# A change to a kernel

A Trainium2 kernel in raw Bass. Each change is traced through the code before it is run; then its result is given, and at the end why.

## The inputs

From the reference program:

~~~python
kernel_name = 'mk_seq_preln_d1_jaxref_r4_0068f0'
~~~

The reference program's inputs, by name, type and shape:

~~~text
L0_attn_x_in: float32 [4, 2048, 256]
L0_attn_W_in: float32 [256, 512]
L0_attn_W_x: float32 [256, 288]
L0_attn_W_dt: float32 [256, 256]
L0_attn_b_dt: float32 [256]
L0_attn_A_log: float32 [256, 16]
L0_attn_D_param: float32 [256]
L0_attn_W_out: float32 [256, 256]
L0_attn_ln_g: float32 [256]
L0_attn_ln_b: float32 [256]
L0_ffn_W_r: float32 [256, 256]
L0_ffn_W_k: float32 [256, 256]
L0_ffn_W_v: float32 [256, 256]
L0_ffn_mu_r: float32 [256]
L0_ffn_mu_k: float32 [256]
~~~

## The kernel

This version passes the check below. Parts that the changes do not touch are left out, as marked.

~~~python
from contextlib import ExitStack
import concourse.bass as bass
from concourse import mybir
P = 128
BATCH, LEN, D = 4, 2048, 256
NS = 16
LC = 512
TB = LC // P
KH = D // P
CPB = LEN // LC
NT = BATCH * CPB
EPS = 1e-5
GN = 4
GROUPS = NS // GN
BG = 2
X_RING = 4
H_RING = 8
DA_BANKS = 4
B_LEAD, C_LAG, Y_LAG = 2, 3, 5
F32 = mybir.dt.float32
ALU = mybir.AluOpType
ACT = mybir.ActivationFunctionType
POOL_COLS = [n for n in range(NS) if n % 2 == 1]
VEC_COLS = [n for n in range(NS) if n % 2 == 0]
POOL_TURN = dict(rs1=0, xb=6, rs2=8, rs3=13)
ACT_TURN = dict(norm1=1, xnT0=3, xnT1=4, x0=6, x1=7, bc=8, dt0=9, dt1=10, softplus=10, z0=11, z1=12,
                k0=2, k1=3, square=3, r0=4, r1=5, sigmoid=5, silu=5, res_copy=0,
                norm2=10, norm3=14, hT0=15, hT1=15, mix_prev=15)
VEC_TURN = dict(mix_k=0, mix_r=1, nm1=1, gate_y=5, gate_z=5, res0=7, res1=8, stats2=8, nm2=9, gv0=8, gv1=9,
                out=10, log1p=11, relu=11, delta=12, u=13, gain=12, x2=12, stats3=13, nm3=14, hT_prev=14, stats1=15)
PE_TURN = dict(k0=1, k1=2, r0=3, r1=4, xnT0=2, xnT1=3, wo0=6, wo1=7, x0=5, x1=6, bc=7, dt0=8, dt1=9, z0=10, z1=11,
               v0=7, v1=8, hT0=14, hT1=15)
def made(cols, n):
    return sum(c <= n for c in cols)
def need(eng, sem, count):
    if not (isinstance(count, int) and count <= 0):
        eng.wait_ge(sem, count)
def mamba_rwkv_layer(nc, x_in, W_in, W_x, W_dt, b_dt, A_log, D_param, W_out, ln_g, ln_b,
                     W_r, W_k, W_v, mu_r, mu_k, out):
    x_v = x_in.rearrange("b (c j p) d -> (b c) p j d", p=P, j=TB)
    out_v = out.rearrange("b (c j p) d -> (b c) p j d", p=P, j=TB)
    bc_dram = nc.dram_tensor("bc_rows_dram", (NT, 2 * NS, LC), F32).ap()
    def halves(w):
        return w.rearrange("(k p) n -> p k n", p=P)
    def column(v):
        return v.rearrange("(k p) -> p k", p=P)
    with ExitStack() as ctx:
        def sb(name, *shape):
            return ctx.enter_context(nc.sbuf_tensor(name, list(shape), F32))
        def ps(name, *shape):
            return ctx.enter_context(nc.psum_tensor(name, list(shape), F32))
        def sem(name):
            return ctx.enter_context(nc.semaphore(name))
# ... lines 54 to 57 left out
        w_out = sb("w_out", P, KH, D)
        w_rT = sb("w_rT", P, KH, D)
        w_kT = sb("w_kT", P, KH, D)
        w_vT = sb("w_vT", P, KH, D)
# ... lines 62 to 92 left out
        hg = sb("hg", P, H_RING, KH, LC)
# ... lines 94 to 96 left out
        gated = sb("gated", P, KH, LC)
        res = sb("res", P, TB, D)
# ... lines 99 to 106 left out
        hT = sb("hT", P, KH, LC + 1)
        xr = sb("xr", P, KH, LC)
        xk = sb("xk", P, KH, LC)
        kact = sb("kact", P, KH, LC)
        r_out = sb("r_out", P, TB, D)
        W_LOADS = 12
        wx_raw = c_ring[:, 0, 0:1, :].rearrange("p a (k n) -> p (a k) n", k=KH)
        wdt_raw = c_ring[:, 0, 1:2, :].rearrange("p a (k n) -> p (a k) n", k=KH)
        wxT = c_ring[:, 0, 2:3, :].rearrange("p a (k n) -> p (a k) n", k=KH)
        raw = [hg[:, m, 0:1, :].rearrange("p a (k n) -> p (a k) n", k=KH) for m in range(3)]
        y_ps = ps("y_ps", P, KH, LC)
        da_ps = ps("da_ps", P, DA_BANKS, LC)
        pre_ps = ps("pre_ps", P, LC)
        post_ps = ps("post_ps", P, LC)
        START_BANKS = [da_ps[:, m, :] for m in range(DA_BANKS)] + [y_ps[:, m, :] for m in range(KH)]
        post_tok = post_ps[:, :].rearrange("p (s d) -> p s d", d=D)
        names = """w_in_loaded w_dt_loaded w_loaded ident0 ident_done flags0 flags_done half_done a_exped a_set omu_set
            dve_waited sp_waited setup_pe setup_ev ln1_done
            x_loaded xres_loaded bc_stored out_stored
            ln1_stat ln1_mv ln1_ve ln1_rs ln1_nm xn_done pre_ready pre_read bc_rows_done
            abs_done exp_done ln_done nc_done rl_done delta_done u_done
            keep_set scan_done carry_saved da_ready dbx_vec dbx_pool g_ready y_added
            y_read gated_done z_done post_ready post_read res_set xb_done
            ln2_stat ln2_mv ln2_ve ln2_rs ln2_nm res_normed ln2_g x2_done
            ln3_stat ln3_mv ln3_ve ln3_rs ln3_nm hn_done prev_done mixed_prev mixed_k mixed_r
            kact_done sig_done ffn_done""".split()
        s = {name: sem(name) for name in names}
        b_loaded = [sem(f"b_loaded{g}") for g in range(GROUPS)]
        c_loaded = [sem(f"c_loaded{g}") for g in range(GROUPS)]
        block = ctx.enter_context(nc.Block())
        PRE = ["xnT0", "xnT1", "x0", "x1", "bc", "dt0", "dt1", "z0", "z1"]
        POST = ["k0", "k1", "r0", "r1", "wo0", "wo1", "v0", "v1", "hT0", "hT1"]
        POST_A = ["wo0", "wo1", "hT0", "hT1"]
        POST_B = ["k0", "k1", "r0", "r1", "v0", "v1"]
        def pre_count(i, unit):
            return len(PRE) * i + PRE.index(unit) + 1
        def post_count(t, unit):
            if isinstance(t, int) and t == 1:
                return POST_A.index(unit) + 1
            if isinstance(t, int) and t == NT + 1:
                return len(POST_A) + len(POST) * (NT - 1) + POST_B.index(unit) + 1
            return len(POST) * (t - 2) + len(POST_A) + POST.index(unit) + 1
        def bank(t, unit):
            if isinstance(t, int) and t == -1:
                return START_BANKS[PRE.index(unit) % len(START_BANKS)]
            return pre_ps
        def steps(eng, step):
            step(-1, 1, pre=True)
            step(0, 0, pre=True, scan=True)
            step(1, 1, pre=True, scan=True, mid=True)
            with eng.Fori(0, (NT - 4) // 2) as pair:
                step(2 * pair + 2, 0, pre=True, scan=True, mid=True, end=True)
                step(2 * pair + 3, 1, pre=True, scan=True, mid=True, end=True)
            step(NT - 2, 0, pre=True, scan=True, mid=True, end=True)
            step(NT - 1, 1, scan=True, mid=True, end=True)
            step(NT, 0, mid=True, end=True)
            step(NT + 1, 1, end=True)
        def column_at(t, par, n, scan, pre, mid):
            if n >= NS:
                return (t + 1, 1 - par, n - NS) if pre else None
            if n < 0:
                return (t - 1, 1 - par, n + NS) if mid else None
            return (t, par, n) if scan else None
        def b_of(n):
            return b_ring[:, n // GN % BG, n % GN:n % GN + 1, :].to_broadcast([P, KH, LC])
        def flat(a):
            return a[:, :, :].rearrange("p k l -> p (k l)")
        def c_of(n):
            return c_ring[:, n // GN % BG, n % GN:n % GN + 1, :].to_broadcast([P, KH, LC])
        @block.sync
        def _(sp):
# ... lines 178 to 188 left out
            for dst, src in loads:
                sp.dma_start(dst, src).then_inc(s["w_loaded"], 16)
            def arrived(sem, count):
                need(sp, sem, count)
                sp.sem_inc(s["sp_waited"], 1)
            def slot_before(i, g):
                return (i, g - BG) if g >= BG else (i - 1, g + BG)
            def load_b(i, g, first=False):
                if not first:
                    before, at = slot_before(i, g)
                    last = GN * at + GN - 1
                    arrived(s["dbx_vec"], len(VEC_COLS) * before + made(VEC_COLS, last))
                    arrived(s["dbx_pool"], len(POOL_COLS) * before + made(POOL_COLS, last))
                sp.dma_start(b_ring[:, g % BG, :, :],
                             bc_dram[i, GN * g:GN * g + GN, :].partition_broadcast(P)).then_inc(b_loaded[g], 16)
            def load_c(i, g, first=False):
                if not first:
                    before, at = slot_before(i, g)
                    arrived(s["g_ready"], NS * before + GN * at + GN)
                sp.dma_start(c_ring[:, g % BG, :, :],
                             bc_dram[i, NS + GN * g:NS + GN * g + GN, :].partition_broadcast(P)).then_inc(c_loaded[g], 16)
            def step(t, par, pre=False, scan=False, mid=False, end=False):
                start = isinstance(t, int) and t == -1
                if mid:
                    arrived(s["ffn_done"], t - 2)
                    arrived(s["x2_done"], t - 1)
                    sp.dma_start(xres[:, 1 - par, :, :], x_v[t - 1]).then_inc(s["xres_loaded"], 16)
                if scan:
                    if not (isinstance(t, int) and t == 0):
                        load_c(t, 1)
                if pre and not (isinstance(t, int) and t == NT - 2):
                    arrived(s["xn_done"], t + 2)
                    sp.dma_start(x_tok[:, :, :], x_v[t + 2]).then_inc(s["x_loaded"], 16)
                if scan:
                    load_b(t, 2)
                    load_c(t, 2)
                    load_b(t, 3)
                if pre:
                    arrived(s["bc_rows_done"], t + 2)
                    sp.dma_start(bc_dram[t + 1], bc_rows[:, :]).then_inc(s["bc_stored"], 16)
                if end:
                    arrived(s["ffn_done"], t - 1)
                    sp.dma_start(out_v[t - 2], r_out[:, :, :]).then_inc(s["out_stored"], 16)
                if scan:
                    load_c(t, 3)
                if pre:
                    arrived(s["bc_stored"], 16 * (t + 2))
                    if start:
                        arrived(s["setup_ev"], 2)
                    load_b(t + 1, 0, start)
                    load_c(t + 1, 0, start)
                    load_b(t + 1, 1, start)
                    if start:
                        load_c(0, 1, True)
            steps(sp, step)
            sp.wait_ge(s["out_stored"], 16 * NT)
        @block.gpsimd
        def _(pool):
# ... lines 247 to 252 left out
            def rsqrt(rs, ln, count):
                need(pool, s[ln + "_ve"], count)
                pool.tensor_tensor(rs[:, :], rs[:, :], neg_half[:, :], ALU.pow).then_inc(s[ln + "_rs"], 1)
            def times_b(i, ip, n):
                need(pool, b_loaded[n // GN], 16 * (i + 1))
                need(pool, s["u_done"], i + 1)
                need(pool, s["scan_done"], KH * (NS * i + n - X_RING + 1))
                pool.tensor_tensor(dbx[:, n % X_RING, :, :], u[:, ip, :, :], b_of(n),
                                   ALU.mult).then_inc(s["dbx_pool"], 1)
            def times_c(i, n):
                need(pool, c_loaded[n // GN], 16 * (i + 1))
                if isinstance(i, int) and i == 0 and n == 0:
                    pool.wait_ge(s["w_loaded"], 16 * W_LOADS)
                need(pool, s["carry_saved"], NS * i + n + 1)
                pool.tensor_tensor(hg[:, n % H_RING, :, :], hg[:, n % H_RING, :, :], c_of(n),
                                   ALU.mult).then_inc(s["g_ready"], 1)
            def step(t, par, pre=False, scan=False, mid=False, end=False):
                nxt = 1 - par
                for n in range(NS):
                    ahead = column_at(t, par, n + B_LEAD, scan, pre, mid)
                    if ahead and ahead[2] in POOL_COLS:
                        times_b(*ahead)
                    behind = column_at(t, par, n - C_LAG, scan, pre, mid)
                    if behind:
                        times_c(behind[0], behind[2])
                    if pre and n == POOL_TURN["rs1"]:
                        rsqrt(rs1, "ln1", t + 2)
                    if mid and n == POOL_TURN["xb"]:
                        need(pool, s["xres_loaded"], 16 * t)
                        pool.tensor_tensor(xres[:, nxt, :, :], xres[:, nxt, :, :],
                                           b_all[:, :].unsqueeze(1).to_broadcast([P, TB, D]),
                                           ALU.add).then_inc(s["xb_done"], 1)
                    if mid and n == POOL_TURN["rs2"]:
                        rsqrt(rs2, "ln2", t)
                    if mid and n == POOL_TURN["rs3"]:
                        rsqrt(rs3, "ln3", t)
            steps(pool, step)
        @block.scalar
        def _(act):
            act.wait_ge(s["flags_done"], 3)
            act.activation(ln_of_1[:, :], notfirst[:, 0:1], ACT.Ln, scale=0.0, bias=1.0).then_inc(s["ln1_done"], 1)
            def norm(dst, src, rs, nm, done):
                for j in range(TB):
                    last = act.activation(dst[:, j, :], src[:, j, :], ACT.Identity,
                                          scale=rs[:, j:j + 1], bias=nm[:, j:j + 1])
                last.then_inc(s[done], 1)
            def exps(i, ip, n):
                need(act, s["delta_done"], i + 1)
                if isinstance(i, int) and i == 0 and n == 0:
                    act.wait_ge(s["pre_read"], len(PRE))
                for h in range(KH):
                    need(act, s["scan_done"], KH * (NS * i + n) + h - DA_BANKS + 1)
                    act.activation(da_ps[:, (KH * n + h) % DA_BANKS, :], delta[:, ip, h, :], ACT.Exp,
                                   scale=a_neg[:, h, n:n + 1]).then_inc(s["da_ready"], 1)
            def step(t, par, pre=False, scan=False, mid=False, end=False):
                nxt = 1 - par
                def from_pre(unit, dst):
                    need(act, s["pre_ready"], pre_count(t + 1, unit))
                    act.activation(dst, bank(t, unit)[:, :], ACT.Copy).then_inc(s["pre_read"], 1)
                def relu_k(m):
                    need(act, s["post_ready"], post_count(t, f"k{m}"))
                    act.activation(kact[:, m, :], post_ps[:, :], ACT.Relu).then_inc(s["post_read"], 1)
                def raw_r(v):
                    need(act, s["out_stored"], 16 * (t - 2))
                    need(act, s["post_ready"], post_count(t, f"r{v}"))
                    act.activation(r_out[:, 2 * v:2 * v + 2, :], post_tok, ACT.Copy).then_inc(s["post_read"], 1)
                def softplus_in(m):
                    need(act, s["pre_ready"], pre_count(t + 1, f"dt{m}"))
                    v = bank(t, f"dt{m}")
                    act.activation(abs_v[:, m, :], v[:, :], ACT.Abs, bias=bdt[:, m:m + 1]).then_inc(s["abs_done"], 1)
                    act.activation(relu_v[:, m, :], v[:, :], ACT.Relu, bias=bdt[:, m:m + 1]).then_inc(s["pre_read"], 1)
                def at(stage):
                    return n == ACT_TURN[stage]
                for n in range(NS):
# ... lines 327 to 329 left out
                    if mid and at("res_copy"):
                        need(act, s["post_ready"], post_count(t - 1, "hT1") if not isinstance(t, int) or t > 1 else 0)
                        act.activation(res[:, :, :], xn_tok[:, nxt, :, :], ACT.Copy).then_inc(s["res_set"], 1)
                    if pre and at("norm1"):
                        need(act, s["ln1_nm"], t + 2)
# ... lines 335 to 338 left out
                            act.activation(one_e[:, 0, 0:KH * NS], a_neg[:, :, :].rearrange("p k n -> p (k n)"),
                                           ACT.Exp).then_inc(s["a_exped"], 1)
                    for m in range(2):
                        if end and at(f"k{m}"):
                            relu_k(m)
                    if end and at("square"):
                        need(act, s["post_read"], post_count(t, "k1"))
                        act.activation(kact[:, :, :], kact[:, :, :], ACT.Square).then_inc(s["kact_done"], 1)
                    for m in range(2):
                        if pre and at(f"xnT{m}"):
                            from_pre(f"xnT{m}", xnT[:, m, :])
                        if end and at(f"r{m}"):
                            raw_r(m)
                    if end and at("sigmoid"):
                        need(act, s["post_read"], post_count(t, "r1"))
                        act.activation(r_out[:, :, :], r_out[:, :, :], ACT.Sigmoid).then_inc(s["sig_done"], 1)
                    if scan and at("silu"):
                        need(act, s["pre_read"], pre_count(t, "z1"))
                        act.activation(zs[:, par, :, :], zs[:, par, :, :], ACT.Silu).then_inc(s["z_done"], 1)
                    for m in range(2):
                        if pre and at(f"x{m}"):
                            need(act, s["gated_done"], t)
                            from_pre(f"x{m}", xT[:, nxt, m, :])
                    if pre and at("bc"):
                        need(act, s["pre_ready"], pre_count(t + 1, "bc"))
                        need(act, s["bc_stored"], 16 * (t + 1))
                        act.activation(bc_rows[:, :], bank(t, "bc")[0:2 * NS, :], ACT.Copy).then_inc(s["pre_read"], 1)
                        need(act, s["pre_read"], pre_count(t + 1, "bc"))
                        act.sem_inc(s["bc_rows_done"], 1)
# ... lines 368 to 384 left out
                    if mid and at("norm3"):
                        need(act, s["ln3_nm"], t)
                        need(act, s["ln2_g"], t)
                        norm(res, xres[:, nxt, :, :], rs3, nm3, "hn_done")
                    for m in range(2):
                        if mid and at(f"hT{m}"):
                            need(act, s["prev_done"], t)
                            need(act, s["post_ready"], post_count(t, f"hT{m}"))
                            act.activation(hT[:, m, 1:LC + 1], post_ps[:, :], ACT.Copy).then_inc(s["post_read"], 1)
                    if mid and at("mix_prev"):
                        need(act, s["post_read"], post_count(t, "hT1"))
                        for k in range(KH):
                            act.activation(xr[:, k, :], hT[:, k, 0:LC], ACT.Copy, scale=omr[:, k:k + 1])
                            last = act.activation(xk[:, k, :], hT[:, k, 0:LC], ACT.Copy, scale=omk[:, k:k + 1])
                        last.then_inc(s["mixed_prev"], 1)
            steps(act, step)
        @block.vector
        def _(dve):
            dve.memset(notfirst[:, :], 1.0).then_inc(s["flags0"], 1)
            dve.wait_ge(s["flags0"], 1)
            dve.memset(notfirst[:, 0:NT:CPB], 0.0).then_inc(s["flags_done"], 1)
            dve.memset(carry[:, :, :], 0.0).then_inc(s["flags_done"], 1)
            dve.memset(hT[:, :, LC:LC + 1], 0.0).then_inc(s["flags_done"], 1)
            def turned_weight(m, dst):
                dve.wait_ge(s["setup_pe"], m + 1)
                dve.tensor_copy(dst, (pre_ps, post_ps)[m % 2][:, :].rearrange("p (k n) -> p k n", k=KH)).then_inc(s["setup_ev"], 1)
            def small_constants():
                dve.wait_ge(s["a_exped"], 1)
                dve.tensor_scalar(a_neg[:, :, :].rearrange("p k n -> p (k n)"), one_e[:, 0, 0:KH * NS], -1.0, None,
                                  ALU.mult).then_inc(s["a_set"], 1)
                dve.wait_ge(s["w_loaded"], 16 * W_LOADS)
                dve.tensor_scalar(omr[:, :], mur[:, :], -1.0, 1.0, ALU.mult, ALU.add).then_inc(s["omu_set"], 1)
                dve.tensor_scalar(omk[:, :], muk[:, :], -1.0, 1.0, ALU.mult, ALU.add).then_inc(s["omu_set"], 1)
            def stats(src, st, mv, rs, ln, count):
                for j in range(TB):
                    last = dve.bn_stats(st[:, j, :], src[:, j, :])
                last.then_inc(s[ln + "_stat"], 1)
                need(dve, s[ln + "_stat"], count)
                dve.sem_inc(s["dve_waited"], 1)
                for j in range(TB):
                    last = dve.bn_aggr(mv[:, j, :], st[:, j, :])
                last.then_inc(s[ln + "_mv"], 1)
                need(dve, s[ln + "_mv"], count)
                dve.tensor_scalar(rs[:, :], mv[:, :, 1], EPS, None, ALU.add).then_inc(s[ln + "_ve"], 1)
            def neg_mean(mv, rs, nm, ln, count):
                need(dve, s[ln + "_rs"], count)
                dve.scalar_tensor_tensor(nm[:, :], mv[:, :, 0], -1.0, rs[:, :], ALU.mult,
                                         ALU.mult).then_inc(s[ln + "_nm"], 1)
            def times_b(i, ip, n):
                need(dve, b_loaded[n // GN], 16 * (i + 1))
                need(dve, s["u_done"], i + 1)
                need(dve, s["scan_done"], KH * (NS * i + n - X_RING + 1))
                dve.tensor_tensor(dbx[:, n % X_RING, :, :], u[:, ip, :, :], b_of(n),
                                  ALU.mult).then_inc(s["dbx_vec"], 1)
            def scans(t, n):
                cols, sem_of = (VEC_COLS, "dbx_vec") if n in VEC_COLS else (POOL_COLS, "dbx_pool")
                need(dve, s[sem_of], len(cols) * t + made(cols, n))
                need(dve, s["carry_saved"], NS * (t - 1) + n + 1)
                need(dve, s["y_added"], NS * t + n - H_RING + 1)
                for h in range(KH):
                    need(dve, s["da_ready"], KH * (NS * t + n) + h + 1)
                    dve.tensor_tensor_scan(hg[:, n % H_RING, h, :], da_ps[:, (KH * n + h) % DA_BANKS, :],
                                           dbx[:, n % X_RING, h, :], carry[:, n, h:h + 1],
                                           ALU.mult, ALU.add).then_inc(s["scan_done"], 1)
            def keep_carries(t, par, n):
                need(dve, s["scan_done"], KH * (NS * t + n + 1))
                slot = (n - 1) % H_RING
                dve.tensor_scalar(carry[:, n - 1:n + 1, :], hg[:, slot:slot + 2, :, LC - 1], keep[:, par:par + 1], None,
                                  ALU.mult).then_inc(s["carry_saved"], 2)
            def step(t, par, pre=False, scan=False, mid=False, end=False):
                nxt = 1 - par
                def residual(v):
                    need(dve, s["post_ready"], post_count(t, f"wo{v}"))
                    need(dve, s["res_set"], t)
                    dve.tensor_tensor(res[:, 2 * v:2 * v + 2, :], post_tok, res[:, 2 * v:2 * v + 2, :],
                                      ALU.add).then_inc(s["post_read"], 1)
                def gate_v(v):
                    need(dve, s["sig_done"], t - 1)
                    need(dve, s["post_ready"], post_count(t, f"v{v}"))
                    dve.tensor_tensor(r_out[:, 2 * v:2 * v + 2, :], r_out[:, 2 * v:2 * v + 2, :], post_tok,
                                      ALU.mult).then_inc(s["post_read"], 1)
                def at(stage):
                    return n == VEC_TURN[stage]
                for n in range(NS):
                    ahead = column_at(t, par, n + 1, scan, pre, mid)
                    if ahead and ahead[2] in VEC_COLS:
                        times_b(*ahead)
# ... lines 472 to 475 left out
                    if n == 0 and scan and not (isinstance(t, int) and t == NT - 1):
                        dve.tensor_copy(keep[:, par:par + 1], notfirst[:, bass.ds(t + 1, 1)]).then_inc(s["keep_set"], 1)
                        need(dve, s["keep_set"], t + 1)
                        dve.sem_inc(s["dve_waited"], 1)
                    if scan and n > 0 and n % 2 == 0:
                        keep_carries(t, par, n - 1)
                    for mix, mu, stage, sums in ((xk, muk, "mix_k", "mixed_k"), (xr, mur, "mix_r", "mixed_r")):
                        if end and at(stage):
                            need(dve, s["mixed_prev"], t - 1)
                            for k in range(KH):
                                last = dve.scalar_tensor_tensor(mix[:, k, :], hT[:, k, 1:LC + 1], mu[:, k:k + 1],
                                                                mix[:, k, :], ALU.mult, ALU.add)
                            last.then_inc(s[sums], 1)
                    if isinstance(t, int) and t == -1 and n == 0:
# ... lines 490 to 497 left out
                    if mid and at("gate_y"):
                        need(dve, s["y_added"], NS * t)
                        for h in range(KH):
                            last = dve.scalar_tensor_tensor(gated[:, h, :], xT[:, nxt, h, :], d_par[:, h:h + 1],
                                                            y_ps[:, h, :], ALU.mult, ALU.add)
                        last.then_inc(s["y_read"], 1)
                    if mid and at("gate_z"):
                        need(dve, s["y_read"], t)
                        need(dve, s["z_done"], t)
                        dve.tensor_tensor(gated[:, :, :], gated[:, :, :], zs[:, nxt, :, :],
                                          ALU.mult).then_inc(s["gated_done"], 1)
                    for v in range(2):
                        if mid and at(f"res{v}"):
                            residual(v)
                    if mid and at("stats2"):
                        need(dve, s["post_read"], post_count(t, "wo1"))
                        stats(res, st2, mv2, rs2, "ln2", t)
                    for v in range(2):
                        if end and at(f"gv{v}"):
                            gate_v(v)
                    if mid and at("nm2"):
                        neg_mean(mv2, rs2, nm2, "ln2", t)
                    if end and at("out"):
                        need(dve, s["post_read"], post_count(t, "v1"))
                        dve.tensor_tensor(r_out[:, :, :], r_out[:, :, :], xres[:, par, :, :],
                                          ALU.add).then_inc(s["ffn_done"], 1)
                    if pre and at("log1p"):
                        need(dve, s["ln_done"], t + 2)
                        dve.scalar_tensor_tensor(flat(one_e), flat(one_e), 1.0, flat(abs_v), ALU.subtract,
                                                 ALU.subtract).then_inc(s["nc_done"], 1)
# ... lines 528 to 532 left out
                    if pre and at("delta"):
                        need(dve, s["rl_done"], t + 2)
                        dve.tensor_tensor(delta[:, nxt, :, :], relu_v[:, :, :], ln_v[:, :, :],
                                          ALU.add).then_inc(s["delta_done"], 1)
                    if pre and at("u"):
                        need(dve, s["delta_done"], t + 2)
                        dve.tensor_tensor(u[:, nxt, :, :], delta[:, nxt, :, :], xT[:, nxt, :, :],
                                          ALU.mult).then_inc(s["u_done"], 1)
                        if isinstance(t, int) and t == -1:
                            for m, w in enumerate((w_rT, w_kT, w_vT)):
                                turned_weight(2 + m, w[:, :, :])
                    if mid and at("gain"):
                        need(dve, s["res_normed"], t)
                        dve.tensor_tensor(res[:, :, :], res[:, :, :], g_all[:, :].unsqueeze(1).to_broadcast([P, TB, D]),
                                          ALU.mult).then_inc(s["ln2_g"], 1)
                    if mid and at("x2"):
                        need(dve, s["xb_done"], t)
                        need(dve, s["ln2_g"], t)
                        dve.tensor_tensor(xres[:, nxt, :, :], xres[:, nxt, :, :], res[:, :, :],
                                          ALU.add).then_inc(s["x2_done"], 1)
                    if mid and at("stats3"):
                        need(dve, s["x2_done"], t)
# ... lines 555 to 557 left out
                    if mid and at("hT_prev"):
                        need(dve, s["mixed_k"], t - 1)
                        need(dve, s["mixed_r"], t - 1)
                        dve.tensor_scalar(hT[:, :, 0], hT[:, :, LC], notfirst[:, bass.ds(t - 1, 1)], None,
                                          ALU.mult).then_inc(s["prev_done"], 1)
                    if pre and at("stats1") and not (isinstance(t, int) and t == NT - 2):
                        need(dve, s["x_loaded"], 16 * (t + 3))
# ... lines 565 to 567 left out
        def _(pe):
            pe.wait_ge(s["ident_done"], 1)
            def turn_weight(m, src):
                dst = (pre_ps, post_ps)[m % 2]
                for k in range(KH):
                    for c in range(KH):
                        last = pe.transpose(dst[:, c * D + k * P:c * D + k * P + P], src[:, k, c * P:(c + 1) * P],
                                            ident[:, :])
                last.then_inc(s["setup_pe"], 1)
            pe.wait_ge(s["w_dt_loaded"], 32)
            turn_weight(0, wx_raw)
            pe.wait_ge(s["setup_ev"], 1)
            for m in range(KH):
                for k in range(KH):
# ... lines 582 to 584 left out
            def turn_ffn_weights():
                pe.wait_ge(s["w_loaded"], 16 * W_LOADS)
                for m, src in enumerate(raw):
                    pe.wait_ge(s["setup_ev"], 1 + m)
                    turn_weight(2 + m, src)
            def add_up(i, n):
                need(pe, s["g_ready"], NS * i + n + 1)
                if n == 0:
                    need(pe, s["y_read"], i)
                for h in range(KH):
                    last = pe.matmul(y_ps[:, h, :], ident[:, :], hg[:, n % H_RING, h, :],
                                     start=n == 0, stop=n == NS - 1)
                last.then_inc(s["y_added"], 1)
            def project(out, w, x, cols):
                for k in range(KH):
                    last = pe.matmul(out, w[:, k, cols], x[:, k, :], start=k == 0, stop=k == KH - 1)
                return last
            def by_token(v, xT_, w):
                for b in range(2):
                    for k in range(KH):
                        last = pe.matmul(post_tok[:, b, :], xT_[:, k, (2 * v + b) * P:(2 * v + b + 1) * P], w[:, k, :],
                                         start=k == 0, stop=k == KH - 1)
                return last
            def turned(bank, src, k):
                for j in range(TB):
                    last = pe.transpose(bank[:, j * P:(j + 1) * P], src[:, j, k * P:(k + 1) * P], ident[:, :])
                return last
            def step(t, par, pre=False, scan=False, mid=False, end=False):
                nxt = 1 - par
                i = t + 1
                def pre_unit(unit):
# ... lines 616 to 623 left out
                    elif unit in ("x0", "x1"):
                        need(pe, s["pre_read"], pre_count(i, "xnT1"))
                        if start:
                            pe.wait_ge(s["w_in_loaded"], 16)
                        last = project(out[:, :], w_in, xnT, cols)
                    elif unit in ("z0", "z1"):
                        last = project(out[:, :], w_in, xnT, slice(D + m * P, D + (m + 1) * P))
                    elif unit == "bc":
                        need(pe, s["pre_read"], pre_count(i, "x1"))
                        if start:
                            pe.wait_ge(s["w_loaded"], 16 * W_LOADS)
                        last = project(out[0:2 * NS, :], w_bc, xT[:, nxt, :, :], slice(0, 2 * NS))
                    else:
                        if start:
                            pe.wait_ge(s["setup_ev"], 2)
                        last = project(out[:, :], w_dtx, xT[:, nxt, :, :], cols)
                    last.then_inc(s["pre_ready"], 1)
                def post_unit(unit):
                    need(pe, s["post_read"], post_count(t, unit) - 1)
                    m = int(unit[-1])
                    cols = slice(m * P, (m + 1) * P)
                    if unit[:2] == "wo":
                        need(pe, s["gated_done"], t)
                        last = by_token(m, gated, w_out)
                    elif unit[:2] == "hT":
                        need(pe, s["hn_done"], t)
                        last = turned(post_ps, res, m)
                    elif unit[0] == "k":
                        need(pe, s["mixed_k"], t - 1)
                        last = project(post_ps[:, :], w_kT, xk, cols)
                    elif unit[0] == "r":
                        need(pe, s["mixed_r"], t - 1)
                        last = by_token(m, xr, w_rT)
                    else:
                        need(pe, s["kact_done"], t - 1)
                        last = by_token(m, kact, w_vT)
                    last.then_inc(s["post_ready"], 1)
                for n in range(NS):
                    for unit in PRE + POST:
                        if n == PE_TURN[unit]:
                            if unit in PRE and pre:
                                pre_unit(unit)
                            if (unit in POST_A and mid) or (unit in POST_B and end):
                                post_unit(unit)
                    if isinstance(t, int) and t == -1 and n == PE_TURN["z1"]:
                        turn_ffn_weights()
                        pe.wait_ge(s["setup_ev"], 5)
                    behind = column_at(t, par, n - Y_LAG, scan, pre, mid)
                    if behind:
                        add_up(behind[0], behind[2])
            steps(pe, step)
_INS = ["L0_attn_x_in", "L0_attn_W_in", "L0_attn_W_x", "L0_attn_W_dt", "L0_attn_b_dt", "L0_attn_A_log",
        "L0_attn_D_param", "L0_attn_W_out", "L0_attn_ln_g", "L0_attn_ln_b", "L0_ffn_W_r", "L0_ffn_W_k",
        "L0_ffn_W_v", "L0_ffn_mu_r", "L0_ffn_mu_k"]
_OUT = ((BATCH, LEN, D), "float32")
def kernel(**inputs):
# ... lines 680 to 685 left out
    for name in _INS:
        a = _np.ascontiguousarray(inputs[name])
        arrays[f"in_{name}_dram"] = a
        args.append(nc.dram_tensor(f"in_{name}_dram", a.shape, _mybir.dt.from_np(a.dtype), kind="ExternalInput").ap())
    shape, dtype = _OUT
    args.append(nc.dram_tensor("out_0_dram", shape, _mybir.dt.from_np(_np.dtype(dtype)), kind="ExternalOutput").ap())
# ... lines 692 to 695 left out
~~~

## The check

Each version is built for the chip and then run in the instruction-level simulator with its race detector on. The run must end, and the outputs must be finite and agree with the reference within bounds. A version can fail by a data race, a semaphore race, a deadlock, NaN or inf, wrong values, a read of memory that it has not written, or a refusal by the build. The simulator fills memory that was never written with NaN and refuses most reads of bytes that still belong to an earlier tile.

## Change 1, to the kernel above

~~~diff
--- before.py
+++ after.py
@@ -17,6 +17,7 @@
 H_RING = 8
 DA_BANKS = 4
 B_LEAD, C_LAG, Y_LAG = 2, 3, 5
+LAST_VEC_C = [8, 10, 12, 14, 15]
 F32 = mybir.dt.float32
 ALU = mybir.AluOpType
 ACT = mybir.ActivationFunctionType
@@ -119,14 +120,13 @@
         pre_ps = ps("pre_ps", P, LC)
         post_ps = ps("post_ps", P, LC)
         START_BANKS = [da_ps[:, m, :] for m in range(DA_BANKS)] + [y_ps[:, m, :] for m in range(KH)]
-        post_tok = post_ps[:, :].rearrange("p (s d) -> p s d", d=D)
         names = """w_in_loaded w_dt_loaded w_loaded ident0 ident_done flags0 flags_done half_done a_exped a_set omu_set
             dve_waited sp_waited setup_pe setup_ev ln1_done
             x_loaded xres_loaded bc_stored out_stored
             ln1_stat ln1_mv ln1_ve ln1_rs ln1_nm xn_done pre_ready pre_read bc_rows_done
             abs_done exp_done ln_done nc_done rl_done delta_done u_done
-            keep_set scan_done carry_saved da_ready dbx_vec dbx_pool g_ready y_added
-            y_read gated_done z_done post_ready post_read res_set xb_done
+            keep_set scan_done carry_saved da_ready dbx_vec dbx_pool g_ready g_last_ready y_added
+            y_read gated_done z_done post_ready post_read tail_read0 tail_read1 res_set xb_done
             ln2_stat ln2_mv ln2_ve ln2_rs ln2_nm res_normed ln2_g x2_done
             ln3_stat ln3_mv ln3_ve ln3_rs ln3_nm hn_done prev_done mixed_prev mixed_k mixed_r
             kact_done sig_done ffn_done""".split()
@@ -134,10 +134,10 @@
         b_loaded = [sem(f"b_loaded{g}") for g in range(GROUPS)]
         c_loaded = [sem(f"c_loaded{g}") for g in range(GROUPS)]
         block = ctx.enter_context(nc.Block())
-        PRE = ["xnT0", "xnT1", "x0", "x1", "bc", "dt0", "dt1", "z0", "z1"]
-        POST = ["k0", "k1", "r0", "r1", "wo0", "wo1", "v0", "v1", "hT0", "hT1"]
-        POST_A = ["wo0", "wo1", "hT0", "hT1"]
-        POST_B = ["k0", "k1", "r0", "r1", "v0", "v1"]
+        PRE = sorted(["xnT0", "xnT1", "x0", "x1", "bc", "dt0", "dt1", "z0", "z1"], key=PE_TURN.get)
+        POST = sorted(["k0", "k1", "r0", "r1", "wo0", "wo1", "v0", "v1", "hT0", "hT1"], key=PE_TURN.get)
+        POST_A = [unit for unit in POST if unit[:2] in ("wo", "hT")]
+        POST_B = [unit for unit in POST if unit not in POST_A]
         def pre_count(i, unit):
             return len(PRE) * i + PRE.index(unit) + 1
         def post_count(t, unit):
@@ -150,6 +150,27 @@
             if isinstance(t, int) and t == -1:
                 return START_BANKS[PRE.index(unit) % len(START_BANKS)]
             return pre_ps
+        def post_bank(t, unit):
+            at = tail_index(t, unit)
+            return post_ps if at is None else (pre_ps, post_ps)[at % 2]
+        def tail_index(t, unit):
+            if isinstance(t, int) and t >= NT:
+                return post_count(t, unit) - post_count(NT, POST[0])
+        def read_sem(t, unit):
+            at = tail_index(t, unit)
+            return s["post_read"] if at is None else s[f"tail_read{at % 2}"]
+        def need_read(eng, t, unit, before=0):
+            at = tail_index(t, unit)
+            if at is None:
+                need(eng, s["post_read"], post_count(t, unit) - before)
+            elif at < before:
+                need(eng, s["post_read"], post_count(t, unit) - before)
+            else:
+                need(eng, s[f"tail_read{(at - before) % 2}"], (at - before) // 2 + 1)
+        def by_block(b):
+            return b[:, :].rearrange("p (s d) -> p s d", d=D)
+        def vec_c(i, n):
+            return isinstance(i, int) and i == NT - 1 and n in LAST_VEC_C
         def steps(eng, step):
             step(-1, 1, pre=True)
             step(0, 0, pre=True, scan=True)
@@ -204,7 +225,12 @@
             def load_c(i, g, first=False):
                 if not first:
                     before, at = slot_before(i, g)
-                    arrived(s["g_ready"], NS * before + GN * at + GN)
+                    columns = GN * at + GN
+                    if isinstance(i, int) and before == NT - 1:
+                        on_vec = made(LAST_VEC_C, columns - 1)
+                        columns -= on_vec
+                        arrived(s["g_last_ready"], on_vec)
+                    arrived(s["g_ready"], NS * before + columns)
                 sp.dma_start(c_ring[:, g % BG, :, :],
                              bc_dram[i, NS + GN * g:NS + GN * g + GN, :].partition_broadcast(P)).then_inc(c_loaded[g], 16)
             def step(t, par, pre=False, scan=False, mid=False, end=False):
@@ -273,7 +299,7 @@
                     if ahead and ahead[2] in POOL_COLS:
                         times_b(*ahead)
                     behind = column_at(t, par, n - C_LAG, scan, pre, mid)
-                    if behind:
+                    if behind and not vec_c(behind[0], behind[2]):
                         times_c(behind[0], behind[2])
                     if pre and n == POOL_TURN["rs1"]:
                         rsqrt(rs1, "ln1", t + 2)
@@ -311,11 +337,13 @@
                     act.activation(dst, bank(t, unit)[:, :], ACT.Copy).then_inc(s["pre_read"], 1)
                 def relu_k(m):
                     need(act, s["post_ready"], post_count(t, f"k{m}"))
-                    act.activation(kact[:, m, :], post_ps[:, :], ACT.Relu).then_inc(s["post_read"], 1)
+                    act.activation(kact[:, m, :], post_bank(t, f"k{m}")[:, :],
+                                   ACT.Relu).then_inc(read_sem(t, f"k{m}"), 1)
                 def raw_r(v):
                     need(act, s["out_stored"], 16 * (t - 2))
                     need(act, s["post_ready"], post_count(t, f"r{v}"))
-                    act.activation(r_out[:, 2 * v:2 * v + 2, :], post_tok, ACT.Copy).then_inc(s["post_read"], 1)
+                    act.activation(r_out[:, 2 * v:2 * v + 2, :], by_block(post_bank(t, f"r{v}")),
+                                   ACT.Copy).then_inc(read_sem(t, f"r{v}"), 1)
                 def softplus_in(m):
                     need(act, s["pre_ready"], pre_count(t + 1, f"dt{m}"))
                     v = bank(t, f"dt{m}")
@@ -342,7 +370,8 @@
                         if end and at(f"k{m}"):
                             relu_k(m)
                     if end and at("square"):
-                        need(act, s["post_read"], post_count(t, "k1"))
+                        need_read(act, t, "k0")
+                        need_read(act, t, "k1")
                         act.activation(kact[:, :, :], kact[:, :, :], ACT.Square).then_inc(s["kact_done"], 1)
                     for m in range(2):
                         if pre and at(f"xnT{m}"):
@@ -350,10 +379,11 @@
                         if end and at(f"r{m}"):
                             raw_r(m)
                     if end and at("sigmoid"):
-                        need(act, s["post_read"], post_count(t, "r1"))
+                        need_read(act, t, "r0")
+                        need_read(act, t, "r1")
                         act.activation(r_out[:, :, :], r_out[:, :, :], ACT.Sigmoid).then_inc(s["sig_done"], 1)
                     if scan and at("silu"):
-                        need(act, s["pre_read"], pre_count(t, "z1"))
+                        need(act, s["pre_read"], pre_count(t, PRE[-1]))
                         act.activation(zs[:, par, :, :], zs[:, par, :, :], ACT.Silu).then_inc(s["z_done"], 1)
                     for m in range(2):
                         if pre and at(f"x{m}"):
@@ -390,9 +420,11 @@
                         if mid and at(f"hT{m}"):
                             need(act, s["prev_done"], t)
                             need(act, s["post_ready"], post_count(t, f"hT{m}"))
-                            act.activation(hT[:, m, 1:LC + 1], post_ps[:, :], ACT.Copy).then_inc(s["post_read"], 1)
+                            act.activation(hT[:, m, 1:LC + 1], post_bank(t, f"hT{m}")[:, :],
+                                           ACT.Copy).then_inc(read_sem(t, f"hT{m}"), 1)
                     if mid and at("mix_prev"):
-                        need(act, s["post_read"], post_count(t, "hT1"))
+                        need_read(act, t, "hT0")
+                        need_read(act, t, "hT1")
                         for k in range(KH):
                             act.activation(xr[:, k, :], hT[:, k, 0:LC], ACT.Copy, scale=omr[:, k:k + 1])
                             last = act.activation(xk[:, k, :], hT[:, k, 0:LC], ACT.Copy, scale=omk[:, k:k + 1])
@@ -446,6 +478,11 @@
                     dve.tensor_tensor_scan(hg[:, n % H_RING, h, :], da_ps[:, (KH * n + h) % DA_BANKS, :],
                                            dbx[:, n % X_RING, h, :], carry[:, n, h:h + 1],
                                            ALU.mult, ALU.add).then_inc(s["scan_done"], 1)
+            def times_c(i, n):
+                need(dve, c_loaded[n // GN], 16 * (i + 1))
+                need(dve, s["carry_saved"], NS * i + n + 1)
+                dve.tensor_tensor(hg[:, n % H_RING, :, :], hg[:, n % H_RING, :, :], c_of(n),
+                                  ALU.mult).then_inc(s["g_last_ready"], 1)
             def keep_carries(t, par, n):
                 need(dve, s["scan_done"], KH * (NS * t + n + 1))
                 slot = (n - 1) % H_RING
@@ -456,13 +493,13 @@
                 def residual(v):
                     need(dve, s["post_ready"], post_count(t, f"wo{v}"))
                     need(dve, s["res_set"], t)
-                    dve.tensor_tensor(res[:, 2 * v:2 * v + 2, :], post_tok, res[:, 2 * v:2 * v + 2, :],
-                                      ALU.add).then_inc(s["post_read"], 1)
+                    dve.tensor_tensor(res[:, 2 * v:2 * v + 2, :], by_block(post_bank(t, f"wo{v}")),
+                                      res[:, 2 * v:2 * v + 2, :], ALU.add).then_inc(read_sem(t, f"wo{v}"), 1)
                 def gate_v(v):
                     need(dve, s["sig_done"], t - 1)
                     need(dve, s["post_ready"], post_count(t, f"v{v}"))
-                    dve.tensor_tensor(r_out[:, 2 * v:2 * v + 2, :], r_out[:, 2 * v:2 * v + 2, :], post_tok,
-                                      ALU.mult).then_inc(s["post_read"], 1)
+                    dve.tensor_tensor(r_out[:, 2 * v:2 * v + 2, :], r_out[:, 2 * v:2 * v + 2, :],
+                                      by_block(post_bank(t, f"v{v}")), ALU.mult).then_inc(read_sem(t, f"v{v}"), 1)
                 def at(stage):
                     return n == VEC_TURN[stage]
                 for n in range(NS):
@@ -479,6 +516,9 @@
                         dve.sem_inc(s["dve_waited"], 1)
                     if scan and n > 0 and n % 2 == 0:
                         keep_carries(t, par, n - 1)
+                    behind = column_at(t, par, n - C_LAG, scan, pre, mid)
+                    if behind and vec_c(behind[0], behind[2]):
+                        times_c(behind[0], behind[2])
                     for mix, mu, stage, sums in ((xk, muk, "mix_k", "mixed_k"), (xr, mur, "mix_r", "mixed_r")):
                         if end and at(stage):
                             need(dve, s["mixed_prev"], t - 1)
@@ -510,7 +550,8 @@
                         if mid and at(f"res{v}"):
                             residual(v)
                     if mid and at("stats2"):
-                        need(dve, s["post_read"], post_count(t, "wo1"))
+                        need_read(dve, t, "wo0")
+                        need_read(dve, t, "wo1")
                         stats(res, st2, mv2, rs2, "ln2", t)
                     for v in range(2):
                         if end and at(f"gv{v}"):
@@ -518,7 +559,8 @@
                     if mid and at("nm2"):
                         neg_mean(mv2, rs2, nm2, "ln2", t)
                     if end and at("out"):
-                        need(dve, s["post_read"], post_count(t, "v1"))
+                        need_read(dve, t, "v0")
+                        need_read(dve, t, "v1")
                         dve.tensor_tensor(r_out[:, :, :], r_out[:, :, :], xres[:, par, :, :],
                                           ALU.add).then_inc(s["ffn_done"], 1)
                     if pre and at("log1p"):
@@ -588,7 +630,11 @@
                     pe.wait_ge(s["setup_ev"], 1 + m)
                     turn_weight(2 + m, src)
             def add_up(i, n):
-                need(pe, s["g_ready"], NS * i + n + 1)
+                if isinstance(i, int) and i == NT - 1:
+                    need(pe, s["g_last_ready"], made(LAST_VEC_C, n))
+                    need(pe, s["g_ready"], NS * i + n + 1 - made(LAST_VEC_C, n))
+                else:
+                    need(pe, s["g_ready"], NS * i + n + 1)
                 if n == 0:
                     need(pe, s["y_read"], i)
                 for h in range(KH):
@@ -599,10 +645,10 @@
                 for k in range(KH):
                     last = pe.matmul(out, w[:, k, cols], x[:, k, :], start=k == 0, stop=k == KH - 1)
                 return last
-            def by_token(v, xT_, w):
+            def by_token(out, v, xT_, w):
                 for b in range(2):
                     for k in range(KH):
-                        last = pe.matmul(post_tok[:, b, :], xT_[:, k, (2 * v + b) * P:(2 * v + b + 1) * P], w[:, k, :],
+                        last = pe.matmul(by_block(out)[:, b, :], xT_[:, k, (2 * v + b) * P:(2 * v + b + 1) * P], w[:, k, :],
                                          start=k == 0, stop=k == KH - 1)
                 return last
             def turned(bank, src, k):
@@ -639,24 +685,28 @@
                         last = project(out[:, :], w_dtx, xT[:, nxt, :, :], cols)
                     last.then_inc(s["pre_ready"], 1)
                 def post_unit(unit):
-                    need(pe, s["post_read"], post_count(t, unit) - 1)
+                    if tail_index(t, unit) == 0:
+                        pe.wait_ge(s["pre_read"], len(PRE) * NT)
+                    else:
+                        need_read(pe, t, unit, before=1 if tail_index(t, unit) is None else 2)
                     m = int(unit[-1])
                     cols = slice(m * P, (m + 1) * P)
+                    out = post_bank(t, unit)
                     if unit[:2] == "wo":
                         need(pe, s["gated_done"], t)
-                        last = by_token(m, gated, w_out)
+                        last = by_token(out, m, gated, w_out)
                     elif unit[:2] == "hT":
                         need(pe, s["hn_done"], t)
-                        last = turned(post_ps, res, m)
+                        last = turned(out, res, m)
                     elif unit[0] == "k":
                         need(pe, s["mixed_k"], t - 1)
-                        last = project(post_ps[:, :], w_kT, xk, cols)
+                        last = project(out[:, :], w_kT, xk, cols)
                     elif unit[0] == "r":
                         need(pe, s["mixed_r"], t - 1)
-                        last = by_token(m, xr, w_rT)
+                        last = by_token(out, m, xr, w_rT)
                     else:
                         need(pe, s["kact_done"], t - 1)
-                        last = by_token(m, kact, w_vT)
+                        last = by_token(out, m, kact, w_vT)
                     last.then_inc(s["post_ready"], 1)
                 for n in range(NS):
                     for unit in PRE + POST:
~~~

### Trace

1. Diff, hunk by hunk.
 - Adds `LAST_VEC_C = [8, 10, 12, 14, 15]`.
 - Drops `post_tok`; adds semaphores `g_last_ready`, `tail_read0`, `tail_read1`.
 - `PRE`, `POST`, `POST_A`, `POST_B` are built by sorting on `PE_TURN`.
 - Adds `post_bank`, `tail_index`, `read_sem`, `need_read`, `by_block`, `vec_c`.
 - SP `load_c` splits its wait between `g_ready` and `g_last_ready`.
 - Pool skips `times_c` for `vec_c` columns.
 - ACT `relu_k`, `raw_r`, `hT` copies and the waits before square, sigmoid, mix_prev use the new bank and semaphores; silu uses `PRE[-1]`.
 - DVE gains `times_c` on `hg` and `c_ring`; `residual`, `gate_v`, stats2 and out use the new bank and semaphores.
 - PE `add_up` waits on both g semaphores; `by_token` takes `out`; `post_unit` picks its bank and wait.

2. Sorted lists. `PE_TURN` gives PRE turns 2,3,5,6,7,8,9,10,11, so PRE keeps its order and `PRE[-1]` is z1. POST turns are k 1,2, r 3,4, wo 6,7, v 7,8, hT 14,15. wo1 and v0 tie at 7, and Python's stable sort keeps wo1 first. PE issues in `for unit in PRE + POST`, so wo1 precedes v0 there too. POST_A and POST_B come out as before, and every count is unchanged.

3. Tail indices. NT = 16. `post_count(16,"k0")` = 10*14+4+1 = 145, so step 16 covers indices 0 (k0) to 9 (hT1). Step 17: 4+10*15+1 = 155 for k0, index 10, and v1 is 15. Steps 16 and 17 are called with plain ints outside `Fori`; inside it `t` is symbolic and `tail_index` returns None. The two indexings join without a gap.

4. Is `pre_ps` free when tail unit 0 writes it? `pe.wait_ge(s["pre_read"], len(PRE) * NT)` asks for 144. PRE runs in steps -1 to 14, sixteen steps of nine readings, hence exactly 144. Every reading of `pre_ps` has completed by then; step -1 used `START_BANKS`. Lines with some of the z readings are left out, but z1 was already counted by silu's wait, so the total is consistent.

5. Is `post_ps` free when unit 1 (k1) writes it? `at < before` (1 < 2) gives `post_read >= 146 - 2 = 144`. Step 1 gives 4 readings and steps 2 to 15 give 140, total 144. All old readings are covered, and the wait can be met, since no tail reading is included.

6. Units 2 onward. Unit 2 (r0, `pre_ps`) waits `tail_read0 >= 1`; unit 3 waits `tail_read1 >= 1`; unit 8 (hT0) waits `tail_read0 >= 4`; unit 15 waits `tail_read1 >= 7`. Each names the previous user of the same bank.
 Could increments from two engines meet one wait in either order? On `tail_read0` the readers are ACT (k0, r0), DVE (wo0, v0), ACT (hT0, k0, r0), DVE (v0). Reader `at` waits `post_ready` for its unit, and PE issued that unit only after reader `at-2` had incremented. The increments therefore form a single chain per semaphore, and value m means one reader only.

7. Bank conflicts. Each of the two tiles is 512 fp32, which is 2 KiB. By the Trainium skill's PSUM page that is one bank, and two engines must not touch one bank and quadrant together. PE writing unit `at+1` while unit `at` is read uses the other bank; unit `at+2` waits as in step 6. `y_ps` and `da_ps` have their own banks. PSUM total remains 2+4+1+1 = 8 banks.

8. Consumers that need both halves. Formerly one wait on `post_read` covered the pair. Now square has `need_read` for k0 and k1: `tail_read0 >= 1`, `tail_read1 >= 1`. Sigmoid: both >= 2. stats2: both >= 3. out in step 16: indices 6 and 7, both >= 4. mix_prev: indices 8 and 9, both >= 5. In step 17, square takes >= 6, sigmoid >= 7, out >= 8. Each half is named, so no writing in flight is missed.

9. Did the old strict alternation protect SBUF? `kact`: relu_k in step 17 waits `post_ready` 155, after v1's matmuls (index 7); the TensorE page says matmuls complete in program order. `xr`, `xk`: mix_prev waits hT1, which follows r1. `r_out`: raw_r waits `out_stored`. `hT`: copies wait `prev_done`, which follows both mixes. `res`: res_copy waits `post_ready` hT1 of the prior step. Nothing relied on one bank alone.

10. DVE `times_c` placement. In step 15, columns 8, 10, 12 come at n = 11, 13, 15; in step 16, `n - 3` = -2 and -1 give 14 and 15 at n = 1, 2. Both i values are the int 15. Pool skips the same five. Columns 13, 11, 9 stay on Pool.
 Before multiplying, `carry_saved >= 16*15+n+1`: pair (8,9) is saved at n = 10, (10,11) at 12, (12,13) at 14. Lines 472 to 475 are left out, so the saving of pair (14,15) is not visible; the earlier Pool wait for column 15 required the same count of 256. That wait also covers the scan writing `hg`, because `keep_carries` waits `scan_done`.

11. Counts for `add_up`. n = 7: `g_ready >= 248`, no last wait. n = 8: last >= 1, `g_ready >= 248`. n = 9: last 1, `g_ready >= 249`, Pool having done 0..7 and 9. n = 15: last 5, `g_ready >= 251`; Pool does 11 of 16. All reachable and exact. Reuse of an `hg` slot remains guarded by `y_added`.

12. `load_c` of tile 15: g = 2 has columns 4, on_vec 0; g = 3 has columns 8, on_vec 0. Pool alone multiplies columns 0..7, so 244 and 248 are right. Zero counts are skipped by `need`. Groups 0 and 1 have `before` = 14 and keep the old count.

13. Does DVE now wait for SP in a cycle? Column 8 at n = 11 needs `load_c(15,2)`, which needs Pool column 3, which needs DVE's carry at n = 4. Column 12 at n = 15 needs `load_c(15,3)`, queued behind the store waiting `ffn_done >= 14`, which DVE gives in step 15 at n = 10, and behind Pool column 7, needing DVE's carry at n = 8. Pool on its way waits for ln2_ve (DVE n = 8). All are earlier DVE work. PE column 8 is added at n = 13; DVE's scan at n = 15 needs only y column 7. gate_y in step 16 at n = 5 follows DVE columns 14 and 15 at n = 1, 2. No cycle.

14. Operands and names. DVE reads SBUF `hg` and a broadcast of `c_ring`, both from partition 0, so no quadrant mismatch arises. `by_block` makes the same view as `post_tok`; every printed use of the latter is replaced. Inner `out` in `post_unit` is local. Three more semaphores leave the named set below the 256 on the core, of which some are reserved.

15. Forecast. The riskiest access is tail k0 writing `pre_ps`, closed by `pe.wait_ge(s["pre_read"], len(PRE) * NT)`; next is the mixed ACT and DVE increment of the tail semaphores, closed by the PE chain of step 6. No fault follows from the printed lines, so a pass is expected.

Verdict before the run: it passes the check (chance of passing: 90 in 100).

### Result

The version passed the check.

## Why change 1 passed

A near version failed with a semaphore race:

~~~text
SemaphoreRace: DVE (I-4321) increments semaphore 149:post_read from 148 to 149 and is not ordered after Activation (I-2403)'s wait for it >= 148, which can be met by Activation (I-2401) (incremented it to 148) and also by this update: on hardware the wait may pass after either.
~~~

From that version to this one (the hunks that bear on the fault; 4 others are left out):

~~~diff
--- before.py
+++ after.py
@@ -127,5 +127,5 @@
             abs_done exp_done ln_done nc_done rl_done delta_done u_done
             keep_set scan_done carry_saved da_ready dbx_vec dbx_pool g_ready g_last_ready y_added
-            y_read gated_done z_done post_ready post_read res_set xb_done
+            y_read gated_done z_done post_ready post_read tail_read0 tail_read1 res_set xb_done
             ln2_stat ln2_mv ln2_ve ln2_rs ln2_nm res_normed ln2_g x2_done
             ln3_stat ln3_mv ln3_ve ln3_rs ln3_nm hn_done prev_done mixed_prev mixed_k mixed_r
@@ -152,7 +152,20 @@
             return pre_ps
         def post_bank(t, unit):
+            at = tail_index(t, unit)
+            return post_ps if at is None else (pre_ps, post_ps)[at % 2]
+        def tail_index(t, unit):
             if isinstance(t, int) and t >= NT:
-                return (pre_ps, post_ps)[(post_count(t, unit) - post_count(NT, POST[0])) % 2]
-            return post_ps
+                return post_count(t, unit) - post_count(NT, POST[0])
+        def read_sem(t, unit):
+            at = tail_index(t, unit)
+            return s["post_read"] if at is None else s[f"tail_read{at % 2}"]
+        def need_read(eng, t, unit, before=0):
+            at = tail_index(t, unit)
+            if at is None:
+                need(eng, s["post_read"], post_count(t, unit) - before)
+            elif at < before:
+                need(eng, s["post_read"], post_count(t, unit) - before)
+            else:
+                need(eng, s[f"tail_read{(at - before) % 2}"], (at - before) // 2 + 1)
         def by_block(b):
             return b[:, :].rearrange("p (s d) -> p s d", d=D)
@@ -325,9 +338,11 @@
                 def relu_k(m):
                     need(act, s["post_ready"], post_count(t, f"k{m}"))
-                    act.activation(kact[:, m, :], post_bank(t, f"k{m}")[:, :], ACT.Relu).then_inc(s["post_read"], 1)
+                    act.activation(kact[:, m, :], post_bank(t, f"k{m}")[:, :],
+                                   ACT.Relu).then_inc(read_sem(t, f"k{m}"), 1)
                 def raw_r(v):
                     need(act, s["out_stored"], 16 * (t - 2))
                     need(act, s["post_ready"], post_count(t, f"r{v}"))
-                    act.activation(r_out[:, 2 * v:2 * v + 2, :], by_block(post_bank(t, f"r{v}")), ACT.Copy).then_inc(s["post_read"], 1)
+                    act.activation(r_out[:, 2 * v:2 * v + 2, :], by_block(post_bank(t, f"r{v}")),
+                                   ACT.Copy).then_inc(read_sem(t, f"r{v}"), 1)
                 def softplus_in(m):
                     need(act, s["pre_ready"], pre_count(t + 1, f"dt{m}"))
@@ -364,5 +380,6 @@
                             raw_r(m)
                     if end and at("sigmoid"):
-                        need(act, s["post_read"], post_count(t, "r1"))
+                        need_read(act, t, "r0")
+                        need_read(act, t, "r1")
                         act.activation(r_out[:, :, :], r_out[:, :, :], ACT.Sigmoid).then_inc(s["sig_done"], 1)
                     if scan and at("silu"):
@@ -476,10 +495,10 @@
                     need(dve, s["res_set"], t)
                     dve.tensor_tensor(res[:, 2 * v:2 * v + 2, :], by_block(post_bank(t, f"wo{v}")),
-                                      res[:, 2 * v:2 * v + 2, :], ALU.add).then_inc(s["post_read"], 1)
+                                      res[:, 2 * v:2 * v + 2, :], ALU.add).then_inc(read_sem(t, f"wo{v}"), 1)
                 def gate_v(v):
                     need(dve, s["sig_done"], t - 1)
                     need(dve, s["post_ready"], post_count(t, f"v{v}"))
                     dve.tensor_tensor(r_out[:, 2 * v:2 * v + 2, :], r_out[:, 2 * v:2 * v + 2, :],
-                                      by_block(post_bank(t, f"v{v}")), ALU.mult).then_inc(s["post_read"], 1)
+                                      by_block(post_bank(t, f"v{v}")), ALU.mult).then_inc(read_sem(t, f"v{v}"), 1)
                 def at(stage):
                     return n == VEC_TURN[stage]
@@ -665,8 +686,8 @@
                     last.then_inc(s["pre_ready"], 1)
                 def post_unit(unit):
-                    tail = isinstance(t, int) and t >= NT
-                    if tail:
+                    if tail_index(t, unit) == 0:
                         pe.wait_ge(s["pre_read"], len(PRE) * NT)
-                    need(pe, s["post_read"], post_count(t, unit) - (2 if tail else 1))
+                    else:
+                        need_read(pe, t, unit, before=1 if tail_index(t, unit) is None else 2)
                     m = int(unit[-1])
                     cols = slice(m * P, (m + 1) * P)
~~~

The riskiest point is the tail, steps 16 and 17, where two banks let two readings be outstanding at once, one on ACT and one on DVE.

The near version counted both in `post_read`. There wo0 (149) was released at 149 - 2 = 147, after r0's reading only, so DVE's wo0 reading was unordered with ACT's r1 reading. ACT's wait for `>= 148` fits the sigmoid's, `post_count(t, "r1")` = 148 at t = 16. It could be met by r1's copy or by DVE's update. The rule behind the message: an increment that a wait did not count must be ordered after that wait or after the increments that the wait counted. PE's wait before wo1, 150 - 2 = 148, had the same ambiguity. It could have let PE overwrite `post_ps` while r1 was being read (not run).

In this version `read_sem` gives each bank's readings their own semaphore. `need_read(eng, t, unit, before=...)` releases unit `at` only after reading `at - 2` of the same bank. So wo0's increment of `tail_read0` from 2 to 3 follows PE's wait for 2, and r1 counts only in `tail_read1`. The sigmoid names both: `need_read(act, t, "r0")` and `need_read(act, t, "r1")`, each `>= 2`.

On a chip. No chip run of this version is shown, and a pass in the simulator leaves that open.

The trace in hindsight. Step 6 decided it: it asked whether increments from two engines could meet one wait and closed that with the per-bank chain. Step 8 added that each half is named. The counts recheck: 145 and 155 for k0, 144 for both `pre_read` and the old `post_read`, and `g_ready` 248, 248, 249, 251 at columns 7, 8, 9, 15. Step 4 leaned partly on left-out z readings, and step 10 on left-out lines for the last pair's carry. The pass settles both doubts for the simulator, along with the cycle question of step 13.

To carry over. When a second PSUM bank lets readings on two engines be outstanding together, check each counter that mixes them: every increment that a wait did not count should be ordered after that wait or after the increments that it counted, for instance through one semaphore per bank.
